# A change to a kernel

A Trainium2 kernel in raw Bass. Each change is traced through the code before it is run; then its result is given, and at the end why.

## The inputs

From the reference program:

~~~python
kernel_name = 'mk_decoder_preln_d4_seqx_r8_0f6668'
~~~

The reference program's inputs, by name, type and shape:

~~~text
x: float32 [64, 64, 128]
ctx_1024: float32 [64, 64, 128]
L0_attn_Wq: float32 [128, 128]
L0_attn_Wk: float32 [128, 128]
L0_attn_Wv: float32 [128, 128]
L0_attn_Wo: float32 [128, 128]
L0_attn_lq1: float32 [8]
L0_attn_lk1: float32 [8]
L0_attn_lq2: float32 [8]
L0_attn_lk2: float32 [8]
L0_attn_ln_g: float32 [16]
L0_attn_ln_b: float32 [16]
L0_ffn_q_node_w: float32 [15, 128]
L0_ffn_q_node_b: float32 [15]
L0_ffn_q_w1: float32 [16, 128, 64]
L0_ffn_q_b1: float32 [16, 64]
L0_ffn_q_w2: float32 [16, 64, 128]
L0_ffn_q_b2: float32 [16, 128]
L0_ffn_k_node_w: float32 [15, 128]
L0_ffn_k_node_b: float32 [15]
L0_ffn_k_w1: float32 [16, 128, 64]
L0_ffn_k_b1: float32 [16, 64]
L0_ffn_k_w2: float32 [16, 64, 128]
L0_ffn_k_b2: float32 [16, 128]
L0_ffn_v_node_w: float32 [15, 128]
L0_ffn_v_node_b: float32 [15]
L0_ffn_v_w1: float32 [16, 128, 64]
L0_ffn_v_b1: float32 [16, 64]
L0_ffn_v_w2: float32 [16, 64, 128]
L0_ffn_v_b2: float32 [16, 128]
L1_attn_Wqkv: float32 [128, 384]
L1_attn_bqkv: float32 [384]
L1_attn_Wout: float32 [128, 128]
L1_attn_bout: float32 [128]
L1_xattn_q_w: float32 [128, 128]
L1_xattn_k_w: float32 [128, 128]
L1_xattn_norm_w: float32 [128]
L1_xattn_gate_w: float32 [128, 128]
L1_xattn_gate_b: float32 [128]
L1_ffn_gate_w: float32 [128, 8]
L1_ffn_gate_b: float32 [8]
L1_ffn_sh_w1: float32 [128, 512]
L1_ffn_sh_b1: float32 [512]
L1_ffn_sh_w2: float32 [512, 128]
L1_ffn_sh_b2: float32 [128]
L1_ffn_ew1: float32 [8, 128, 512]
L1_ffn_eb1: float32 [8, 512]
L1_ffn_ew2: float32 [8, 512, 128]
L1_ffn_eb2: float32 [8, 128]
L2_attn_attention_mask: int32 [4, 512]
L2_attn_Wq: float32 [128, 128]
L2_attn_bq: float32 [128]
L2_attn_Wqa: float32 [128, 128]
L2_attn_bqa: float32 [128]
L2_attn_Wk: float32 [128, 128]
L2_attn_bk: float32 [128]
L2_attn_Wka: float32 [128, 128]
L2_attn_bka: float32 [128]
L2_attn_Wv: float32 [128, 128]
L2_attn_bv: float32 [128]
L2_attn_gamma: float32 [128]
L2_attn_beta: float32 [128]
L2_xattn_wq: float32 [128, 128]
L2_xattn_bq: float32 [128]
L2_xattn_wk: float32 [128, 128]
L2_xattn_bk: float32 [128]
L2_xattn_wv: float32 [128, 128]
L2_xattn_bv: float32 [128]
L2_xattn_wo: float32 [128, 128]
L2_xattn_bo: float32 [128]
L2_ffn_W1: float32 [512, 128]
L2_ffn_b1: float32 [512]
L2_ffn_W2: float32 [128, 512]
L2_ffn_b2: float32 [128]
L3_attn_Wq: float32 [128, 128]
L3_attn_bq: float32 [128]
L3_attn_Wk: float32 [128, 128]
L3_attn_bk: float32 [128]
L3_attn_Wv: float32 [128, 128]
L3_attn_bv: float32 [128]
L3_attn_Wo: float32 [128, 128]
L3_attn_bo: float32 [128]
L3_attn_gamma: float32 [128]
L3_attn_beta: float32 [128]
L3_attn_rel_bias: float32 [16, 32, 32]
L3_xattn_wq: float32 [4, 32, 32]
L3_xattn_wk: float32 [4, 32, 32]
L3_xattn_wv: float32 [4, 32, 32]
L3_xattn_bq: float32 [128]
L3_xattn_bk: float32 [128]
L3_xattn_bv: float32 [128]
L3_ffn_wr: float32 [8, 128]
L3_ffn_w1: float32 [8, 128, 512]
L3_ffn_b1: float32 [8, 512]
L3_ffn_w2: float32 [8, 512, 128]
L3_ffn_b2: float32 [8, 128]
~~~

## The kernel

This version passes the check below. Parts that the changes do not touch are left out, as marked.

~~~python
from contextlib import ExitStack
import concourse.bass as bass
from concourse import mybir
F32 = mybir.dt.float32
BF16 = mybir.dt.bfloat16
ALU = mybir.AluOpType
ACT = mybir.ActivationFunctionType
AX = mybir.AxisListType
P = 128
NB, SL = 64, 64
NT = NB * SL // P
GT = 4
NG = NT // GT
GN = GT * P
NH = 16
# ... lines 16 to 18 left out
LN_EPS = 1e-5
# ... lines 20 to 24 left out
ROWS = ["a1_bv", "a1_bo", "x1_gb", "x1_nw", "a2_bq", "a2_bk", "a2_bv", "a2_bqa", "a2_bka",
# ... lines 26 to 28 left out
        self.sem, self.per = sem, per
    def after(self, g, k=None):
        return g * self.per + (self.per if k is None else k)
class Chain:
    def __init__(self, sem, per):
        self.sem, self.per, self.k, self.base = sem, per, 0, 0
    def link(self, eng, ins, g=0):
        ins.then_inc(self.sem, 1)
        self.k += 1
        eng.wait_ge(self.sem, g * self.per + self.base + self.k)
# ... lines 39 to 44 left out
        self.sem, self.k, self.dyn = sem, 0, 0
    def link(self, eng, ins, g=None):
        ins.then_inc(self.sem, 1)
        self.k += 1
        eng.wait_ge(self.sem, self.dyn + self.k)
    def enter(self, i, per):
        self.dyn, self.per, self.start = i * per, per, self.k
    def leave(self, n):
        assert self.k - self.start == self.per, (self.k - self.start, self.per)
        self.k, self.dyn = self.start + n * self.per, 0
def pipeline(eng, body, links=None, per=0):
# ... lines 56 to 65 left out
def flat(ap):
    return ap.rearrange("p a b -> p (a b)")
def bc(ap, axis, shape):
    return ap.unsqueeze(axis).to_broadcast(shape)
# ... lines 70 to 72 left out
    def sb(self, name, shape, dt=F32):
        return self.ctx.enter_context(self.nc.sbuf_tensor(f"{self.tag}_{name}", shape, dt))
    def ps(self, name, shape, dt=F32):
        return self.ctx.enter_context(self.nc.psum_tensor(f"{self.tag}_{name}", shape, dt))
    def counter(self, name, per=1):
        s = self.nc.alloc_semaphore(f"{self.tag}_{name}")
        self.sems.append(s)
        return Signal(s, per)
    def links(self, name):
        s = self.nc.alloc_semaphore(f"{self.tag}_{name}")
        self.sems.append(s)
        return Links(s)
    def chain(self, name, per):
        s = self.nc.alloc_semaphore(f"{self.tag}_{name}")
        self.sems.append(s)
        return Chain(s, per)
# ... lines 89 to 92 left out
class Norm:
    LINKS = 3
    def __init__(self, ph, tag="ln", width=1, out=None):
        self.stats = ph.sb(f"{tag}_stats", [P, GT, 6])
        self.mv = ph.sb(f"{tag}_mv", [P, GT, 2])
        self.var = ph.sb(f"{tag}_var", [P, GT])
        self.rstd = ph.sb(f"{tag}_rstd", [P, GT])
        self.xn = out if out is not None else ph.sb(f"{tag}_xn", [P, GT, P])
        self.var_ready = ph.counter(f"{tag}_var_ready")
        self.rstd_ready = ph.counter(f"{tag}_rstd_ready")
        self.xn_ready = ph.counter(f"{tag}_xn_ready")
    def stats_part(self, v, chain, g, src, eps=LN_EPS):
        for t in range(GT):
            last = v.bn_stats(self.stats[:, t, :], src(t))
        chain.link(v, last, g)
        v.memset(self.var[:, :], 0.0)
        for t in range(GT):
            last = v.bn_aggr(self.mv[:, t, :], self.stats[:, t, :])
        chain.link(v, last, g)
        v.tensor_scalar(self.var[:, :], self.mv[:, :, 1], eps, None, ALU.add).then_inc(self.var_ready.sem, 1)
    def pool_part(self, pool, k, g):
        pool.wait_ge(self.var_ready.sem, self.var_ready.after(g))
        pool.tensor_tensor(self.rstd[:, :], self.var[:, :], k.neghalf[:, 0:GT], ALU.pow).then_inc(self.rstd_ready.sem, 1)
    def scale_part(self, v, chain, g, src):
        v.wait_ge(self.rstd_ready.sem, self.rstd_ready.after(g))
        for t in range(GT):
            last = v.tensor_scalar(self.xn[:, t, :], src(t), self.mv[:, t, 0:1], self.rstd[:, t:t + 1],
                                   ALU.subtract, ALU.mult)
        last.then_inc(self.xn_ready.sem, 1)
        v.wait_ge(self.xn_ready.sem, self.xn_ready.after(g))
# ... lines 123 to 138 left out
    ph = Phase(nc, "load")
# ... lines 140 to 152 left out
            act.dma_start(k.ident[:, :], d["ident"]).then_inc(made.sem, 16)
# ... lines 154 to 161 left out
def attention(nc, k, d, tag, q, kk, vv, o=None, kv="self", width=8, qb=None, kb=None, vb=None,
              ob=None, affine=None, bias=False, restricted=False, diff=None):
    ph = Phase(nc, tag)
# ... lines 165 to 167 left out
    stats = ph.sb("stats", [P, GT, 6])
    mv = ph.sb("mv", [P, GT, 2])
    var, rstd = ph.sb("var", [P, GT]), ph.sb("rstd", [P, GT])
    xn = ph.sb("xn", [P, GT, P])
# ... lines 172 to 176 left out
    xT = ph.sb("xT", [P, GT, 192])
# ... lines 178 to 190 left out
    S = ph.ps("S", [P, 2, 2, 512])
    TP = ph.ps("TP", [P, 2, 512])
    AV = ph.ps("AV", [P, 512])
    PJ = ph.ps("PJ", [P, 512])
# ... lines 195 to 198 left out
    var_ready, rstd_ready, xn_ready = ph.counter("var_ready"), ph.counter("rstd_ready"), ph.counter("xn_ready")
    var2_ready, rstd2_ready, xn2_ready = ph.counter("var2_ready"), ph.counter("rstd2_ready"), ph.counter("xn2_ready")
    normed_ready = xn2_ready if affine else xn_ready
    x_turned, xT_ready = ph.counter("x_turned"), ph.counter("xT_ready")
# ... lines 203 to 213 left out
    x_biased, x_updated = ph.counter("x_biased"), ph.counter("x_updated")
    links = ph.links("dve_links")
# ... lines 216 to 238 left out
    with block:
# ... lines 240 to 257 left out
        def _(pool):
# ... lines 259 to 283 left out
            def bias_x(g):
                if ob is not None:
                    xg = k.x[:, GT * g:GT * g + GT, :]
# ... lines 287 to 317 left out
        def _(v):
# ... lines 319 to 402 left out
            def update(g):
                xg = k.x[:, GT * g:GT * g + GT, :]
                if not finishing:
                    v.wait_ge(values_taken.sem, values_taken.after(GT * g + GT - 1))
                    v.tensor_tensor(xg, xg, att[:, g % 2, :, :], ALU.add).then_inc(x_updated.sem, 1)
                    return
                if ob is not None:
                    v.wait_ge(x_biased.sem, x_biased.after(g))
                v.wait_ge(projected.sem, projected.after(g))
                v.tensor_tensor(xg, xg, pj, ALU.add).then_inc(x_updated.sem, 1)
# ... lines 413 to 419 left out
            def take_values(i):
                g, t = i // GT, i % GT
                wide = bc(rs[:, i % 2, :], 2, [P, NH, width])
                if diff:
                    links.link(v, v.tensor_scalar(rs[:, i % 2, 1:NH:2], rs[:, i % 2, 1:NH:2], lam[:, 1:2], None, ALU.mult))
                    ins = v.tensor_tensor(two[:, i % 2, :, :], av[:, :, 0:width], wide, ALU.mult)
                    ins.then_inc(values_taken.sem, 1)
                    v.wait_ge(values_taken.sem, values_taken.after(i))
                    ins = v.tensor_tensor(raw[:, g % 2, 8 * t:8 * t + 8, :], two[:, i % 2, 0:NH:2, :], two[:, i % 2, 1:NH:2, :], ALU.add)
# ... lines 429 to 530 left out
        def _(act):
# ... lines 532 to 534 left out
            def take_x(n):
                act.wait_ge(x_turned.sem, x_turned.after(n))
                for lo, hi, w in ((0, 128, 128), (128, 192, 64)):
                    if cross and lo:
                        continue
                    if affine:
                        last = act.activation(xT[:, :, lo:hi], pj[:, :, 0:w], ACT.Identity, bias=k.col(affine[1]), scale=k.col(affine[0]))
                    else:
                        last = act.copy(xT[:, :, lo:hi], pj[:, :, 0:w])
                last.then_inc(xT_ready.sem, 1)
# ... lines 545 to 619 left out
        def _(pe):
# ... lines 621 to 674 left out
            def turn(i):
                pe.wait_ge(weights.sem, weights.after(i))
                ev = e[:, i % 2, :, :].rearrange("p (a h) j -> p a (h j)", h=2)
                for half in range(2):
                    if i:
                        pe.wait_ge(pT_half.sem, 2 * (i - 1) + half + 1)
                    for n in range(4):
                        last = pe.transpose(TP[:, half, P * n:P * n + P], ev[:, 4 * half + n, :], k.ident[:, :])
                    last.then_inc(turned.sem, 1)
# ... lines 684 to 768 left out
def warping(nc, k, d, tag):
    ph = Phase(nc, tag)
# ... lines 771 to 774 left out
    with ExitStack() as part:
        outer, ph.ctx = ph.ctx, part
        norm = Norm(ph)
        ctxb, sq, ones = ph.sb("ctx", [P, GT, P]), ph.sb("sq", [P, GT, P]), ph.sb("ones", [P, P])
        xT, xsqT, cT = ph.sb("xT", [P, GN]), ph.sb("xsqT", [P, GN]), ph.sb("cT", [P, GN])
# ... lines 780 to 782 left out
        x_transposed, c_transposed = ph.counter("x_transposed"), ph.counter("c_transposed")
        xT_ready, cT_ready, product = ph.counter("xT_ready"), ph.counter("cT_ready"), ph.counter("product")
# ... lines 785 to 787 left out
        chain = ph.chain("dve_chain", 3)
        with nc.Block() as block:
# ... lines 790 to 807 left out
            def _(v):
                v.memset(aa[:, :], 0.0).then_inc(ctx_squared.sem, 1)
                v.memset(dist[:, :, :], 0.0).then_inc(written.sem, 32)
                with v.Fori(0, NG) as g:
                    x_t = lambda t: flat(k.x[:, bass.ds(g * GT + t, 1), :])
# ... lines 813 to 857 left out
        ph.ctx = outer
    nc.clear_and_free_semaphores(ph.sems)
    nc.all_engine_barrier()
    ph.sems = []
    with ExitStack() as part:
        outer, ph.ctx = ph.ctx, part
        D = ph.sb("D", [NB, SL, SL])
        R = ph.sb("R", [NB, SP1, SP1])
# ... lines 866 to 872 left out
        fw, bw, st = ph.chain("forward", 2), ph.chain("backward", 3), ph.chain("steps", 0)
        with nc.Block() as block:
# ... lines 875 to 881 left out
            def _(v):
# ... lines 883 to 887 left out
                with v.Fori(0, SL) as i:
                    row = flat(R[:, bass.ds(i, 1), :])
# ... lines 890 to 912 left out
        ph.ctx = outer
    nc.clear_and_free_semaphores(ph.sems)
    nc.all_engine_barrier()
    ph.sems = []
# ... lines 917 to 921 left out
    with nc.Block() as block:
# ... lines 923 to 948 left out
        def _(v):
            v.memset(OUT[:, 0, 0:1], 0.0).then_inc(added.sem, 2)
            with v.Fori(0, NG // 2) as i:
                for u in range(2):
                    g = i * 2 + u
                    v.wait_ge(aligned.sem, aligned.after(g))
                    xg = k.x[:, bass.ds(g * GT, GT), :]
                    v.tensor_tensor(xg, xg, OUT[:, u, :].rearrange("p (t n) -> p t n", t=GT), ALU.add).then_inc(added.sem, 1)
    ph.close()
def trees(nc, k, d, tag):
    ph = Phase(nc, tag)
    NC = 8
    norm = Norm(ph)
    nodes, nodeb = ph.sb("nodes", [P, 45]), ph.sb("nodeb", [P, 3, 15])
    b1, b2 = ph.sb("b1", [P, 3 * NC]), ph.sb("b2", [96, 3, P])
# ... lines 964 to 969 left out
    xT = ph.sb("xT", [P, GN])
# ... lines 971 to 977 left out
    PJ, H, Y, SC = ph.ps("PJ", [P, 512]), ph.ps("H", [P, 4, 512]), ph.ps("Y", [P, 2, 512]), ph.ps("SC", [P, 512])
    setup_in, cleared = ph.counter("setup_in"), ph.counter("cleared")
    x_transposed, xTn_ready, xT_ready = ph.counter("x_transposed"), ph.counter("xTn_ready"), ph.counter("xT_ready")
    selTn_ready = ph.counter("selTn_ready")
    node_scores, sel_ready, sel_turned = ph.counter("node_scores"), ph.counter("sel_ready"), ph.counter("sel_turned")
    selT_ready, hidden = ph.counter("selT_ready", 2), ph.counter("hidden", 3 * NC)
# ... lines 984 to 987 left out
    values, x_updated = ph.counter("values"), ph.counter("x_updated")
    chain = ph.links("dve_chain")
    SCALE = float(P) ** -0.5
    with nc.Block() as block:
# ... lines 992 to 1003 left out
        def _(v):
            v.wait_ge(setup_in.sem, 80)
            v.wait_ge(cleared.sem, 1)
            def stats(g):
                norm.stats_part(v, chain, g, lambda t: flat(k.x[:, bass.ds(g * GT + t, 1), :]))
            def scale(g):
                norm.scale_part(v, chain, g, lambda t: flat(k.x[:, bass.ds(g * GT + t, 1), :]))
# ... lines 1011 to 1067 left out
        def _(act):
# ... lines 1069 to 1073 left out
            def take_x(g):
                act.wait_ge(xTn_ready.sem, xTn_ready.after(g))
                act.copy(xT[:, :], xTn[:, :]).then_inc(xT_ready.sem, 1)
# ... lines 1077 to 1180 left out
def memory_attention(nc, k, d, tag):
    ph = Phase(nc, tag)
    stats, mv = ph.sb("stats", [P, 2, GT, 6]), ph.sb("mv", [P, 2, GT, 2])
    var = ph.sb("var", [P, 2, 2, GT])
    root, nmr, up = ph.sb("root", [P, 2, 2, GT]), ph.sb("nmr", [P, 2, 2, GT]), ph.sb("up", [P, 2, GT])
    xn, raw = ph.sb("xn", [P, 4, GT, P]), ph.sb("raw", [P, GT, P])
    nv, cv = ph.sb("nv", [P, 4, GT, P + 1]), ph.sb("cv", [P, 4, GT, P + 1])
    mask = ph.sb("mask", [P, 2, SL])
    nT, xT, cT = ph.sb("nT", [P, GN]), ph.sb("xT", [P, GN]), ph.sb("cT", [P, GN])
# ... lines 1190 to 1195 left out
    PJ, TP, AV, S = ph.ps("PJ", [P, 3, 512]), ph.ps("TP", [P, 2, 512]), ph.ps("AV", [P, 2, 512]), ph.ps("S", [P, GT, 2, SL])
    setup_in, cleared = ph.counter("setup_in"), ph.counter("cleared")
    ctx_in = [ph.counter(f"ctx_in{r}", 16) for r in range(4)]
    var_ready, root_ready, nmr_ready = ph.counter("var_ready"), ph.counter("root_ready"), ph.counter("nmr_ready")
    raw_ready, xn_ready, n_ready, x_raised = ph.counter("raw_ready"), ph.counter("xn_ready"), ph.counter("n_ready"), ph.counter("x_raised")
# ... lines 1201 to 1205 left out
    x_updated = ph.counter("x_updated")
    links = ph.links("dve_links")
# ... lines 1208 to 1210 left out
    with nc.Block() as block:
# ... lines 1212 to 1230 left out
        def _(v):
            def link(ins):
                links.link(v, ins)
            def norm(g):
                for t in range(GT):
                    last = v.bn_stats(stats[:, g % 2, t, :], k.x[:, GT * g + t, :])
                link(last)
                for t in range(GT):
                    last = v.bn_aggr(mv[:, g % 2, t, :], stats[:, g % 2, t, :])
                link(last)
                v.tensor_scalar(var[:, g % 2, 0, :], mv[:, g % 2, :, 1], LN_EPS, None, ALU.add)
                v.tensor_scalar(var[:, g % 2, 1, :], mv[:, g % 2, :, 1], 1.0 + 1e-6, 1e-6 * LN_EPS, ALU.mult, ALU.add).then_inc(var_ready.sem, 1)
# ... lines 1243 to 1252 left out
            def shift(g):
# ... lines 1254 to 1258 left out
                v.tensor_tensor(e[:, :, :], sv, bc(nmax[:, :], 2, [P, GT, P]), ALU.subtract).then_inc(shifted.sem, 1)
            def bias_gate(g):
# ... lines 1261 to 1263 left out
                v.tensor_tensor(z[:, :, :], grp(PJ[:, 0, :]), bc(k.row("x1_gb"), 1, [P, GT, P]), ALU.add).then_inc(z_ready.sem, 1)
            def take_values(g):
# ... lines 1266 to 1276 left out
                xg = k.x[:, GT * g:GT * g + GT, :]
                v.scalar_tensor_tensor(xg, hh[:, :, :], 0.5, xg, ALU.mult, ALU.add).then_inc(x_updated.sem, 1)
# ... lines 1279 to 1293 left out
        def _(act):
            def normalize(g):
# ... lines 1296 to 1298 left out
                for t in range(GT):
                    last = act.activation(raw[:, t, :], k.x[:, GT * g + t, :], ACT.Identity,
                                          bias=nmr[:, g % 2, 1, t:t + 1], scale=root[:, g % 2, 1, t:t + 1])
# ... lines 1302 to 1304 left out
                for t in range(GT):
                    last = act.activation(xn[:, g % 4, t, :], k.x[:, GT * g + t, :], ACT.Identity,
                                          bias=nmr[:, g % 2, 0, t:t + 1], scale=root[:, g % 2, 0, t:t + 1])
                last.then_inc(xn_ready.sem, 1)
                act.wait_ge(xn_ready.sem, xn_ready.after(g))
# ... lines 1310 to 1313 left out
            def take_turned(g):
                for n, dst in enumerate((nT, xT, cT)):
# ... lines 1316 to 1321 left out
                    act.copy(dst[:, :], PJ[:, n, :]).then_inc(turned_taken.sem, 1)
            def take_products(g):
                for n, dst in enumerate((qT, kl, km)):
# ... lines 1325 to 1327 left out
                    act.mul(dst[:, :], PJ[:, n, :], float(P) ** -0.5 if n == 0 else 1.0).then_inc(products_taken.sem, 1)
# ... lines 1329 to 1337 left out
            def open_gate(g):
                act.wait_ge(z_ready.sem, z_ready.after(g))
                if g >= 3:
                    act.wait_ge(x_updated.sem, x_updated.after(g - 3))
                act.activation(al[:, g % 3, :, :], z[:, :, :], ACT.Tanh, scale=0.5).then_inc(alpha.sem, 1)
            def take_weights(g):
                for n in range(2):
# ... lines 1345 to 1347 left out
                    act.copy(eT[:, 2 * n:2 * n + 2, :, :].rearrange("p t a j -> p (t a j)"), TP[:, n, :]).then_inc(wT_ready.sem, 1)
# ... lines 1349 to 1363 left out
        def _(pe):
            def turn(g):
                pe.wait_ge(n_ready.sem, n_ready.after(g))
                if g:
                    pe.wait_ge(z_ready.sem, z_ready.after(g - 1))
                    pe.wait_ge(products_taken.sem, products_taken.after(g - 1))
                for t in range(GT):
                    last = pe.transpose(PJ[:, 0, P * t:P * t + P], nv[:, g % 4, t, 0:P], k.ident[:, :])
                last.then_inc(turned.sem, 1)
                pe.wait_ge(xn_ready.sem, xn_ready.after(g))
                for t in range(GT):
                    last = pe.transpose(PJ[:, 1, P * t:P * t + P], xn[:, g % 4, t, :], k.ident[:, :])
                last.then_inc(turned.sem, 1)
                pe.wait_ge(ctx_in[g % 4].sem, ctx_in[g % 4].after(g // 4))
                for t in range(GT):
                    last = pe.transpose(PJ[:, 2, P * t:P * t + P], cv[:, g % 4, t, 0:P], k.ident[:, :])
                last.then_inc(turned.sem, 1)
            def project(g):
                for n, (w, src) in enumerate((("x1_q", nT), ("x1_k", nT), ("x1_k", cT))):
                    pe.wait_ge(turned_taken.sem, turned_taken.after(g, n + 1))
                    pe.matmul(PJ[:, n, :], k.mat(w), src[:, :], start=True, stop=True).then_inc(products.sem, 1)
# ... lines 1385 to 1432 left out
def pooling(nc, k, d, tag):
    ph = Phase(nc, tag)
# ... lines 1435 to 1437 left out
    stats, mv = ph.sb("stats", [P, 2, GT, 6]), ph.sb("mv", [P, 2, GT, 2])
    var, rstd, nmr = ph.sb("var", [P, 2, GT]), ph.sb("rstd", [P, 2, GT]), ph.sb("nmr", [P, 2, GT])
    xn = ph.sb("xn", [P, 2, GT, P])
    hT, qT, mT = ph.sb("hT", [P, GN]), ph.sb("qT", [P, GN]), ph.sb("mT", [P, GN])
# ... lines 1442 to 1445 left out
    QKV, A, B = ph.ps("QKV", [P, 3, 512]), ph.ps("A", [P, 512]), ph.ps("B", [P, 512])
    L, C = ph.ps("L", [P, 2, 512]), ph.ps("C", [P, 512])
    setup_in, bias_ready, scaled_bias = ph.counter("setup_in"), ph.counter("bias_ready"), ph.counter("scaled_bias")
    var_ready, rstd_ready, nmr_ready, xn_ready = (ph.counter(n) for n in ("var_ready", "rstd_ready", "nmr_ready", "xn_ready"))
# ... lines 1450 to 1458 left out
    links = ph.links("dve_links")
# ... lines 1460 to 1462 left out
    with nc.Block() as block:
# ... lines 1464 to 1468 left out
        def _(pool):
            pool.memset(ones[:, :], 1.0).then_inc(bias_ready.sem, 1)
            for g in range(NG):
                pool.wait_ge(var_ready.sem, var_ready.after(g))
                pool.tensor_tensor(rstd[:, g % 2, :], var[:, g % 2, :], k.neghalf[:, 0:GT], ALU.pow).then_inc(rstd_ready.sem, 1)
        @block.vector
        def _(v):
            def link(ins):
                links.link(v, ins)
            def norm(g):
                for t in range(GT):
                    last = v.bn_stats(stats[:, g % 2, t, :], k.x[:, GT * g + t, :])
                link(last)
                for t in range(GT):
                    last = v.bn_aggr(mv[:, g % 2, t, :], stats[:, g % 2, t, :])
                link(last)
                v.tensor_scalar(var[:, g % 2, :], mv[:, g % 2, :, 1], 1.0 + LN_EPS, LN_EPS * LN_EPS, ALU.mult, ALU.add).then_inc(var_ready.sem, 1)
            def shift_mean(g):
                v.wait_ge(rstd_ready.sem, rstd_ready.after(g))
                v.scalar_tensor_tensor(nmr[:, g % 2, :], mv[:, g % 2, :, 0], -1.0, rstd[:, g % 2, :], ALU.mult, ALU.mult).then_inc(nmr_ready.sem, 1)
            def take_qkv(g):
                v.wait_ge(qkv_product.sem, qkv_product.after(g))
                bias = k.rows[:, ROWS.index("a2_bq"):ROWS.index("a2_bq") + 3, :]
                v.tensor_tensor(qkv[:, g % 3, :, :, :], QKV[:, :, :].rearrange("p a (t n) -> p a t n", t=GT),
                                bc(bias, 2, [P, 3, GT, P]), ALU.add).then_inc(qkv_ready.sem, 1)
# ... lines 1494 to 1496 left out
            def weigh(g, n):
                v.wait_ge(weights[n].sem, weights[n].after(g))
                link(v.reciprocal(rs[:, n, g % 2, :], rs[:, n, g % 2, :]))
# ... lines 1500 to 1514 left out
            def finish(g):
                v.wait_ge(sums[1].sem, sums[1].after(g))
                ins = v.scalar_tensor_tensor(tail[:, :, :], grp(C[:, :]), inv[:, 0:1], qkv[:, g % 3, 2, :, :], ALU.mult, ALU.mult)
                ins.then_inc(tail_ready.sem, 1)
                v.wait_ge(tail_ready.sem, tail_ready.after(g))
                xg = k.x[:, GT * g:GT * g + GT, :]
                v.tensor_tensor(xg, xg, tail[:, :, :], ALU.add)
            lbv = lb[:, :, :, :]
            for n, name in enumerate(("a2_bqa", "a2_bka")):
                r = ROWS.index(name)
                last = v.tensor_scalar(lbv[:, n, :, :], bc(k.rows[0:1, r, :], 1, [1, GT, P]), INV, None, ALU.mult)
            last.then_inc(bias_ready.sem, 1)
            v.wait_ge(setup_in.sem, 32)
            for i in steps:
                if within(i):
                    highest(i, 0)
                if within(i + 2):
                    norm(i + 2)
# ... lines 1533 to 1547 left out
        def _(act):
            def normalize(g):
# ... lines 1550 to 1552 left out
                for t in range(GT):
                    last = act.activation(xn[:, g % 2, t, :], k.x[:, GT * g + t, :], ACT.Identity,
                                          bias=nmr[:, g % 2, t:t + 1], scale=rstd[:, g % 2, t:t + 1])
                last.then_inc(xn_ready.sem, 1)
            def take_x(g):
                act.wait_ge(x_turned.sem, x_turned.after(g))
                if g:
                    act.wait_ge(qkv_product.sem, qkv_product.after(g - 1))
                act.activation(hT[:, :], A[:, :], ACT.Identity, bias=k.col("a2_be"), scale=k.col("a2_ga")).then_inc(hT_ready.sem, 1)
# ... lines 1562 to 1571 left out
            def exps(g, n):
# ... lines 1573 to 1575 left out
                for t in range(GT):
                    last = act.activation(e[:, n, t, :], L[:, n, P * t:P * t + P], ACT.Exp, bias=nmax[:, n, g % 2, t:t + 1],
                                          accum_out=rs[:, n, g % 2, t:t + 1])
                last.then_inc(weights[n].sem, 1)
            for i in steps:
                if within(i - 1):
                    take_m(i - 1)
                if within(i + 1):
                    take_x(i + 1)
# ... lines 1585 to 1593 left out
        def _(pe):
# ... lines 1595 to 1602 left out
            def turn_m(g):
                pe.wait_ge(mixed_ready.sem, mixed_ready.after(g))
                for t in range(GT):
                    last = pe.transpose(B[:, P * t:P * t + P], mixed[:, t, :], k.ident[:, :])
                last.then_inc(m_turned.sem, 1)
            def turn_x(g):
                pe.wait_ge(xn_ready.sem, xn_ready.after(g))
                if g:
                    pe.wait_ge(qT_ready.sem, qT_ready.after(g - 1))
                for t in range(GT):
                    last = pe.transpose(A[:, P * t:P * t + P], xn[:, g % 2, t, :], k.ident[:, :])
# ... lines 1614 to 1623 left out
            def turn_q(g):
                pe.wait_ge(qkv_ready.sem, qkv_ready.after(g))
                for t in range(GT):
                    last = pe.transpose(A[:, P * t:P * t + P], qkv[:, g % 3, 0, t, :], k.ident[:, :])
                last.then_inc(q_turned.sem, 1)
            def total(g, n, where, free):
                pe.wait_ge(summands[n].sem, summands[n].after(g))
                if g or n == 0:
                    if free is not None:
                        pe.wait_ge(*free)
                pe.matmul(where[:, :], tri[:, :], w[:, n, :, :], start=True, stop=True).then_inc(sums[n].sem, 1)
            pe.wait_ge(setup_in.sem, 32)
            pe.wait_ge(bias_ready.sem, 2)
            for i in steps:
                if within(i):
                    make_logits(i, 0, qT, qT_ready, "a2_qa")
                if within(i - 1):
                    turn_m(i - 1)
                if within(i + 1):
                    turn_x(i + 1)
                if within(i - 1):
                    make_logits(i - 1, 1, mT, mT_ready, "a2_ka")
                if within(i + 1):
                    project(i + 1)
                if within(i):
                    total(i, 0, B, (mT_ready.sem, mT_ready.after(i - 1)) if i else None)
                if within(i + 1):
                    turn_q(i + 1)
                if within(i - 1):
                    total(i - 1, 1, C, (tail_ready.sem, tail_ready.after(i - 2)) if i >= 2 else None)
# ... lines 1654 to 1670 stand in the diff
        def _(sp):
            sp.dma_start(flat(w[:, :, :]), d["f2_w"]).then_inc(setup_in.sem, 16)
            sp.dma_start(b1[:, :], d["f2_b1"]).then_inc(setup_in.sem, 16)
# ... lines 1674 to 1743 stand in the diff
    E, F = 8, 4
    CAP = max(8, int(max(1, NB * SL * 2 // E) * 1.25))
    BT, NBAT = 8, NT // 8
    BLK = 256
    NBLK = 2 * NB * SL // BLK + E - 1
    RX, RY, RWT, RR = (8 if shared else 4), 3, 4, 6
    if shared:
        groups = [(None, None, 2) for _ in range(NBLK)]
    else:
        groups = [(e, lo, min(4, CAP // P - lo)) for e in range(E) for lo in range(0, CAP // P, 4)]
    NGR = len(groups)
    GW = max(n for _, _, n in groups)
    slots, back = k.slots[tag], k.back[tag]
    WR = d["f1_ew"].shape[1]
    router, rb = ph.sb("router", [P, E]), ph.sb("rb", [P, E])
    tri, ones = ph.sb("tri", [P, P]), ph.sb("ones", [P, P])
    rev, first, ids = ph.sb("rev", [P, E]), ph.sb("first", [P, E]), ph.sb("ids", [P, 2, NT])
    stats, mv = ph.sb("stats", [P, NT, 6]), ph.sb("mv", [P, NT, 2])
    var, rstd = ph.sb("var", [P, NT]), ph.sb("rstd", [P, NT])
    payf = ph.sb("pay", [P, 2 * NT * RW])
    pay = payf[:, :].rearrange("p (c t n) -> p c t n", c=2, t=NT)
    got = payf[:, 0:2 * NT * P].rearrange("p (t n) -> p t n", t=NT)
    lg, eq = ph.sb("lg", [P, 2, NT, E]), ph.sb("eq", [P, 2, NT, E])
    oh, at = ph.sb("oh", [P, 2, NT, E]), ph.sb("at", [P, 2, NT, E])
    sel, v0 = ph.sb("sel", [P, NT, E]), ph.sb("v0", [P, NT, E])
    cnt, before = ph.sb("cnt", [P, NBAT, E]), ph.sb("before", [P, NBAT + 1, BT, E])
    top, key = ph.sb("top", [P, 2, NT]), ph.sb("key", [P, 2, NT])
# ... lines 1771 to 1775 left out
    row = ph.sb("row", [P, RR, GW], mybir.dt.uint32)
    PJ, LG, H, Y = ph.ps("PJ", [P, 2, 512]), ph.ps("LG", [P, 512]), ph.ps("H", [P, F, 512]), ph.ps("Y", [P, 512])
# ... lines 1778 to 1789 left out
    else:
        xTall = ph.sb("xT", [P, 2, 512])
        w1 = k.moe[:, 0:E * 512].rearrange("p (e n) -> p e n", e=E)
        w2 = k.moe[:, E * 512:2 * E * 512].rearrange("p (e c n) -> p e c n", e=E, c=F)
        b1, b2r = ph.sb("b1", [P, E * F]), ph.sb("b2r", [P, E, P])
    setup_in, late_in, ones_made = ph.counter("setup_in"), ph.counter("late_in"), ph.counter("ones_made")
    links = ph.links("dve_links")
    var_ready, rstd_ready = ph.counter("var_ready"), ph.counter("rstd_ready")
    xn_ready, copied = ph.counter("xn_ready"), ph.counter("copied")
    x_turned, xT_ready, logits = ph.counter("x_turned", 2), ph.counter("xT_ready", 2), ph.counter("logits")
# ... lines 1800 to 1804 left out
    xs_turned, xsT_ready, hidden, h_ready = ph.counter("xs_turned"), ph.counter("xsT_ready"), ph.counter("hidden", F), ph.counter("h_ready", F)
# ... lines 1806 to 1816 left out
    W = BT * E
    def sent_after(i):
        return 16 * sum(n for j, (_, _, n) in enumerate(groups) if j % RY == i % RY and j <= i)
    def weights(i):
        if not shared:
            e = groups[i][0]
            return w1[:, e, :], w2[:, e, :, :], b1[:, F * e:F * e + F], b2r[:, e, :]
# ... lines 1824 to 1826 left out
    def hid(i, c, n):
        return H[:, c, 0:P * n]
    with nc.Block() as block:
        @block.sync
        def _(sp):
# ... lines 1832 to 1835 left out
            sp.dma_start(first[:, :], d["first"]).then_inc(late_in.sem, 16)
# ... lines 1837 to 1841 left out
            else:
                sp.dma_start(b1[:, :], d[f"{tag}_b1"]).then_inc(late_in.sem, 16)
                sp.dma_start(b2r[:, :, :], d[f"{tag}_b2r"].rearrange("p (e n) -> p e n", e=E)).then_inc(late_in.sem, 16)
            def load_weights(i):
# ... lines 1846 to 1848 left out
                sp.dma_start(wt[:, i % RWT, :], d["f1_ew"][bass.ds(at_w, P), :]).then_inc(wt_in[i % RWT].sem, 16)
            def load_slots(i):
                e, lo, n = groups[i]
                if shared:
                    at_x = sp.value_load(table[0:1, 0, i:i + 1], min_val=0, max_val=E * NB * SL)
                    src = slots[bass.ds(at_x, BLK), :]
# ... lines 1855 to 1880 left out
        def _(pool):
# ... lines 1882 to 1885 left out
            def root(b):
                s = slice(BT * b, BT * b + BT)
                pool.wait_ge(var_ready.sem, var_ready.after(b))
                pool.tensor_tensor(rstd[:, s], var[:, s], k.neghalf[:, 0:BT], ALU.pow).then_inc(rstd_ready.sem, 1)
# ... lines 1890 to 1893 left out
            for b in range(NBAT):
                pool.wait_ge(slot_ready.sem, slot_ready.after(b))
                pool.wait_ge(copied.sem, copied.after(b))
                for c in range(2):
                    for t in range(BT * b, BT * b + BT):
                        pool.indirect_dma_start(out=slots[:, :], out_offset=bass.IndirectOffsetOnAxis(ap=slot[:, c, t:t + 1], axis=0),
# ... lines 1900 to 1902 left out
            for i, (e, lo, n) in enumerate(groups):
                pool.wait_ge(ys_ready.sem, ys_ready.after(i))
                for t in range(n):
                    pool.indirect_dma_start(out=back[:, :], out_offset=bass.IndirectOffsetOnAxis(ap=row[:, i % RR, t:t + 1], axis=0),
                                            in_=ys[:, i % RY, t, :], in_offset=None).then_inc(sent[i % RY].sem, 16)
        @block.vector
        def _(v):
            def link(ins, fill=None):
                ins.then_inc(links.sem, 1)
                links.k += 1
                if fill is not None:
                    fill()
                v.wait_ge(links.sem, links.k)
            def norm_stats(b):
                for t in range(BT * b, BT * b + BT):
                    last = v.bn_stats(stats[:, t, :], k.x[:, t, :])
                link(last)
                for t in range(BT * b, BT * b + BT):
                    last = v.bn_aggr(mv[:, t, :], stats[:, t, :])
                link(last)
                s = slice(BT * b, BT * b + BT)
                v.tensor_scalar(var[:, s], mv[:, s, 1], LN_EPS, None, ALU.add).then_inc(var_ready.sem, 1)
            def scale(b, j):
                if b >= NBAT:
                    return
                if j == 0:
                    v.wait_ge(rstd_ready.sem, rstd_ready.after(b))
                t = BT * b + j
                ins = v.tensor_scalar(pay[:, 0, t, 0:P], k.x[:, t, :], mv[:, t, 0:1], rstd[:, t:t + 1], ALU.subtract, ALU.mult)
                if j == BT - 1:
                    ins.then_inc(xn_ready.sem, 1)
            def choose(b):
# ... lines 1935 to 1938 left out
                ins = v.tensor_tensor(lg[:, 0, s, :], LG[:, 0:W].rearrange("p (t e) -> p t e", e=E), bc(rb[:, :], 1, shape), ALU.add)
                ins.then_inc(logits_taken.sem, 1)
                v.wait_ge(logits_taken.sem, logits_taken.after(b))
                link(v.tensor_reduce(top[:, 0, s], lg[:, 0, s, :], AX.X, ALU.max), lambda: scale(b + 1, 0))
                if shared:
                    v.tensor_tensor(pe_[:, s, :], lg[:, 0, s, :], bc(top[:, 0, s], 2, shape), ALU.subtract).then_inc(gap_ready.sem, 1)
                    scale(b + 1, 1)
                    v.wait_ge(e2_ready.sem, e2_ready.after(b))
                    link(v.tensor_reduce(den[:, s], pe_[:, s, :], AX.X, ALU.add), lambda: scale(b + 1, 2))
                    link(v.reciprocal(den[:, s], den[:, s]), lambda: scale(b + 1, 3))
                    link(v.tensor_tensor(lg[:, 0, s, :], pe_[:, s, :], bc(den[:, s], 2, shape), ALU.mult))
                    link(v.tensor_reduce(top[:, 0, s], lg[:, 0, s, :], AX.X, ALU.max))
                for c in range(2):
                    if c:
                        link(v.tensor_reduce(top[:, 1, s], lg[:, 1, s, :], AX.X, ALU.max), lambda: scale(b + 1, 4))
                        if not shared:
                            v.tensor_tensor(gap[:, s], top[:, 1, s], top[:, 0, s], ALU.subtract).then_inc(gap_ready.sem, 1)
                    early = not shared and c == 0
                    link(v.tensor_tensor(eq[:, c, s, :], lg[:, c, s, :], bc(top[:, c, s], 2, shape), ALU.is_equal),
# ... lines 1958 to 1976 left out
                v.tensor_tensor(before[:, b + 1, :, :], before[:, b, :, :], bc(cnt[:, b, :], 1, shape), ALU.add).then_inc(ones_made.sem, 1)
# ... lines 1978 to 1985 left out
                ins = v.tensor_tensor(v0[:, s, :], Y[:, 0:W].rearrange("p (t e) -> p t e", e=E) if not shared
                                      else H[:, 3, 0:W].rearrange("p (t e) -> p t e", e=E), bc(first[:, :], 1, shape), ALU.add)
                ins.then_inc(places_taken.sem, 1)
# ... lines 1989 to 1996 left out
            def take_shared(n):
                xg = k.x[:, 4 * n:4 * n + 4, :]
                link(v.tensor_tensor(xg, xg, pay[:, 0, 4 * n:4 * n + 4, 0:P], ALU.add))
                v.wait_ge(sh_out.sem, sh_out.after(n))
                ins = v.tensor_tensor(yb[:, :, :], Y[:, :].rearrange("p (t c) -> p t c", c=P), bc(parts(sh)[3], 1, [P, 4, P]), ALU.add)
                ins.then_inc(sh_taken.sem, 1)
# ... lines 2003 to 2037 left out
            def take_x(i):
                e, lo, n = groups[i]
                v.wait_ge(xs_turned.sem, xs_turned.after(i))
                if i >= 2:
                    v.wait_ge(hidden.sem, hidden.after(i - 2))
                v.tensor_copy(xsT[:, i % 2, 0:P * n], PJ[:, i % 2, 0:P * n]).then_inc(xsT_ready.sem, 1)
                if shared:
                    link(v.tensor_scalar(fill[:, i % RR, :], xs[:, i % RX, 0:n, P], float(2 * NB * SL), float(BLK * (i % RY)), ALU.is_ge, ALU.mult))
                    v.tensor_tensor(row[:, i % RR, 0:n], fill[:, i % RR, :], xs[:, i % RX, 0:n, P], ALU.add)
                else:
                    v.tensor_copy(row[:, i % RR, 0:n], xs[:, i % RX, 0:n, P])
            def take_y(i):
# ... lines 2050 to 2052 left out
                ins = v.tensor_tensor(yb[:, 0:n, :], Y[:, 0:P * n].rearrange("p (t c) -> p t c", c=P), bc(weights(i)[3], 1, shape), ALU.add)
                ins.then_inc(y_taken.sem, 1)
# ... lines 2055 to 2057 left out
                v.tensor_tensor(ys[:, i % RY, 0:n, :], yb[:, 0:n, :], bc(xs[:, i % RX, 0:n, P + 1], 2, shape), ALU.mult).then_inc(ys_ready.sem, 1)
# ... lines 2059 to 2071 left out
        def _(act):
            def copy_rows(b):
                act.copy(pay[:, 1, BT * b:BT * b + BT, 0:P], pay[:, 0, BT * b:BT * b + BT, 0:P]).then_inc(copied.sem, 1)
            def take_turned(b):
                for n in range(2):
# ... lines 2077 to 2079 left out
                    act.copy(xTall[:, 2 * b + n if shared else n, :], PJ[:, n, :]).then_inc(xT_ready.sem, 1)
# ... lines 2081 to 2087 left out
            def shared_gelu(n):
                w = parts(sh)
                for c in range(F):
# ... lines 2091 to 2093 left out
                    act.activation(h[:, n % 2, c, :], H[:, c % 2, :], ACT.Gelu_apprx_tanh, bias=w[2][:, c:c + 1]).then_inc(sh_ready.sem, 1)
# ... lines 2095 to 2110 left out
            for i, (e, lo, n) in enumerate(groups):
                if shared:
                    act.wait_ge(wt_in[i % RWT].sem, wt_in[i % RWT].after(i // RWT))
                for c in range(F):
                    act.wait_ge(hidden.sem, hidden.after(i, c + 1))
                    if i >= 2:
                        act.wait_ge(out.sem, out.after(i - 2))
                    act.activation(h[:, i % 2, c, 0:P * n], hid(i, c, n), ACT.Gelu_apprx_tanh, bias=weights(i)[2][:, c:c + 1])\
                        .then_inc(h_ready.sem, 1)
        @block.tensor
        def _(pe):
            def turn_x(b):
                pe.wait_ge(xn_ready.sem, xn_ready.after(b))
                for n in range(2):
                    if b:
                        pe.wait_ge(xT_ready.sem, xT_ready.after(b - 1, n + 1))
# ... lines 2127 to 2129 left out
            def make_logits(b):
                if b:
                    pe.wait_ge(logits_taken.sem, logits_taken.after(b - 1))
                for n in range(2):
                    pe.wait_ge(xT_ready.sem, xT_ready.after(b, n + 1))
# ... lines 2135 to 2188 left out
            def turn(i):
                e, lo, n = groups[i]
                pe.wait_ge(xs_in[i % RX].sem, xs_in[i % RX].after(i // RX))
                if i >= 2:
                    pe.wait_ge(xsT_ready.sem, xsT_ready.after(i - 2))
                for t in range(n):
                    last = pe.transpose(PJ[:, i % 2, P * t:P * t + P], xs[:, i % RX, t, 0:P], k.ident[:, :])
                last.then_inc(xs_turned.sem, 1)
# ... lines 2197 to 2335 left out
        sb = lambda name, shape, dt=F32: ctx.enter_context(nc.sbuf_tensor(name, shape, dt))
# ... lines 2337 to 2340 left out
        k.ident = sb("ident", [P, P])
        k.neghalf = sb("neghalf", [P, 32])
# ... lines 2343 to 2352 left out
        k.row = lambda n: k.rows[:, ROWS.index(n), :]
# ... lines 2354 to 2375 left out
    ph = Phase(nc, "store")
# ... lines 2377 to 2395 left out
~~~

## The check

Each version is built for the chip and then run in the instruction-level simulator with its race detector on. The run must end, and the outputs must be finite and agree with the reference within bounds. A version can fail by a data race, a semaphore race, a deadlock, NaN or inf, wrong values, a read of memory that it has not written, or a refusal by the build. The simulator fills memory that was never written with NaN and refuses most reads of bytes that still belong to an earlier tile. The race detector takes semaphore waits and drains, with what follows from them, as order. Queue order serves between TensorE's matmuls and transposes, except in the row-tile case below; on another engine it does not order a compute instruction's write after an earlier compute instruction's read, whatever the distance. It also counts as data races, when nothing orders them, two engines on one PSUM bank and 32-partition quadrant, reads included; two matmuls from different row tiles of one tiling mode into one bank and quadrant; and two Pool instructions in which different Q7 cores both read or both write the same 16 partitions, the cores being counted from each operand's start partition. A wait on an engine's compute instruction covers its earlier compute instructions. Most reads of SBUF or PSUM bytes last written under another tensor's name are refused, padding included.

## Change 1, to the kernel above

~~~diff
--- before.py
+++ after.py
@@ -1654,17 +1654,20 @@
     ph.close()
 def ternary(nc, k, d, tag):
     ph = Phase(nc, tag)
-    norm = Norm(ph)
     w = ph.sb("w", [P, 2, 512])
     b1, ones = ph.sb("b1", [P, 4]), ph.sb("ones", [P, P])
     ab, gm = ph.sb("ab", [P, 2]), ph.sb("gm", [P, 2])
-    xT, h = ph.sb("xT", [P, GN]), ph.sb("h", [P, 4, GN])
-    PJ, H, Y, G = ph.ps("PJ", [P, 512]), ph.ps("H", [P, 4, 512]), ph.ps("Y", [P, 512]), ph.ps("G", [P, 2])
+    stats, mv = ph.sb("stats", [P, 2, GT, 6]), ph.sb("mv", [P, 2, GT, 2])
+    var, rstd, xn = ph.sb("var", [P, 2, GT]), ph.sb("rstd", [P, 2, GT]), ph.sb("xn", [P, 2, GT, P])
+    xT, h = ph.sb("xT", [P, 2, GN]), ph.sb("h", [P, 2, 4, GN])
+    PJ, H, Y, G = ph.ps("PJ", [P, 512]), ph.ps("H", [P, 4, 512]), ph.ps("Y", [P, 2, 512]), ph.ps("G", [P, 2])
     setup_in, ones_made, abs_ready, gamma_sum, ternary_ready = (ph.counter(n) for n in (
         "setup_in", "ones_made", "abs_ready", "gamma_sum", "ternary_ready"))
-    x_transposed, xT_ready, product, x_updated = (ph.counter(n) for n in ("x_transposed", "xT_ready", "product", "x_updated"))
+    var_ready, rstd_ready, xn_ready = ph.counter("var_ready"), ph.counter("rstd_ready"), ph.counter("xn_ready")
+    x_transposed, xT_ready, product = ph.counter("x_transposed"), ph.counter("xT_ready"), ph.counter("product")
+    bias_added, x_updated = ph.counter("bias_added"), ph.counter("x_updated")
     hidden, h_ready = ph.counter("hidden", 4), ph.counter("h_ready", 4)
-    st, chain = ph.chain("setup_chain", 0), ph.links("dve_chain")
+    links = ph.links("dve_links")
     MAGIC = 1.5 * 2.0 ** 23
     with nc.Block() as block:
         @block.sync
@@ -1674,70 +1677,114 @@
         @block.gpsimd
         def _(pool):
             pool.memset(ones[:, :], 1.0).then_inc(ones_made.sem, 1)
-            with pool.Fori(0, NG) as g:
-                norm.pool_part(pool, k, g)
+            for g in range(NG):
+                pool.wait_ge(var_ready.sem, var_ready.after(g))
+                pool.tensor_tensor(rstd[:, g % 2, :], var[:, g % 2, :], k.neghalf[:, 0:GT], ALU.pow).then_inc(rstd_ready.sem, 1)
         @block.vector
         def _(v):
+            def link(ins):
+                links.link(v, ins)
+            def norm(g):
+                for t in range(GT):
+                    last = v.bn_stats(stats[:, g % 2, t, :], k.x[:, GT * g + t, :])
+                link(last)
+                for t in range(GT):
+                    last = v.bn_aggr(mv[:, g % 2, t, :], stats[:, g % 2, t, :])
+                link(last)
+                v.tensor_scalar(var[:, g % 2, :], mv[:, g % 2, :, 1], LN_EPS, None, ALU.add).then_inc(var_ready.sem, 1)
+            def scale(g):
+                v.wait_ge(rstd_ready.sem, rstd_ready.after(g))
+                if g >= 2:
+                    v.wait_ge(x_transposed.sem, x_transposed.after(g - 2))
+                for t in range(GT):
+                    last = v.tensor_scalar(xn[:, g % 2, t, :], k.x[:, GT * g + t, :], mv[:, g % 2, t, 0:1], rstd[:, g % 2, t:t + 1],
+                                           ALU.subtract, ALU.mult)
+                last.then_inc(xn_ready.sem, 1)
+            def add_bias(g):
+                xg = k.x[:, GT * g:GT * g + GT, :]
+                v.wait_ge(xn_ready.sem, xn_ready.after(g))
+                v.tensor_tensor(xg, xg, bc(k.row("f2_b2"), 1, [P, GT, P]), ALU.add).then_inc(bias_added.sem, 1)
+            def update(g):
+                xg = k.x[:, GT * g:GT * g + GT, :]
+                v.wait_ge(bias_added.sem, bias_added.after(g))
+                v.wait_ge(product.sem, product.after(g))
+                v.tensor_tensor(xg, xg, Y[:, g % 2, :].rearrange("p (t n) -> p t n", t=GT), ALU.add).then_inc(x_updated.sem, 1)
+            norm(0)
+            norm(1)
+            scale(0)
             v.wait_ge(setup_in.sem, 32)
             v.tensor_reduce(ab[:, :], w[:, :, :], AX.X, ALU.add, apply_absolute_value=True).then_inc(abs_ready.sem, 1)
+            scale(1)
             v.wait_ge(gamma_sum.sem, 1)
-            st.link(v, v.tensor_scalar(gm[:, :], G[:, :], 1.0 / (P * 512), 1e-5, ALU.mult, ALU.add))
-            st.link(v, v.reciprocal(gm[:, :], gm[:, :]))
+            link(v.tensor_scalar(gm[:, :], G[:, :], 1.0 / (P * 512), 1e-5, ALU.mult, ALU.add))
+            link(v.reciprocal(gm[:, :], gm[:, :]))
             for n in range(2):
-                last = v.tensor_scalar(w[:, n, :], w[:, n, :], gm[:, n:n + 1], MAGIC, ALU.mult, ALU.add)
-            st.link(v, last)
-            st.link(v, v.tensor_scalar(w[:, :, :], w[:, :, :], MAGIC, 1.0, ALU.subtract, ALU.min))
-            v.tensor_scalar(w[:, :, :], w[:, :, :], -1.0, None, ALU.max).then_inc(ternary_ready.sem, 1)
-            v.memset(ab[:, :], 0.0).then_inc(x_updated.sem, 1)
-            def norm_group(g, first):
-                x_t = lambda t: flat(k.x[:, bass.ds(g * GT + t, 1), :])
-                norm.stats_part(v, chain, g, x_t)
-                if not first:
-                    v.wait_ge(x_transposed.sem, x_transposed.after(g - 1))
-                norm.scale_part(v, chain, g, x_t)
-            def update(g):
-                xg = k.x[:, bass.ds(g * GT, GT), :]
-                chain.link(v, v.tensor_tensor(xg, xg, bc(k.row("f2_b2"), 1, [P, GT, P]), ALU.add))
-                v.wait_ge(product.sem, product.after(g))
-                v.tensor_tensor(xg, xg, Y[:, :].rearrange("p (t n) -> p t n", t=GT), ALU.add).then_inc(x_updated.sem, 1)
-                v.wait_ge(x_updated.sem, x_updated.after(g) + 1)
-            norm_group(0, True)
-            with v.Fori(1, NG) as g:
-                chain.enter(g - 1, 3)
-                norm_group(g, False)
-                update(g - 1)
-            chain.leave(NG - 1)
-            update(NG - 1)
+                link(v.tensor_scalar(w[:, n, :], w[:, n, :], gm[:, n:n + 1], MAGIC, ALU.mult, ALU.add))
+                link(v.tensor_scalar(w[:, n, :], w[:, n, :], MAGIC, 1.0, ALU.subtract, ALU.min))
+                v.tensor_scalar(w[:, n, :], w[:, n, :], -1.0, None, ALU.max).then_inc(ternary_ready.sem, 1)
+            for i in range(NG):
+                if i + 2 < NG:
+                    norm(i + 2)
+                add_bias(i)
+                if i + 2 < NG:
+                    scale(i + 2)
+                update(i)
         @block.scalar
         def _(act):
+            def take_x(g):
+                act.wait_ge(x_transposed.sem, x_transposed.after(g))
+                if g >= 2:
+                    act.wait_ge(hidden.sem, hidden.after(g - 2))
+                act.copy(xT[:, g % 2, :], PJ[:, :]).then_inc(xT_ready.sem, 1)
+            take_x(0)
             act.wait_ge(setup_in.sem, 32)
-            with act.Fori(0, NG) as g:
-                act.wait_ge(x_transposed.sem, x_transposed.after(g))
-                act.copy(xT[:, :], PJ[:, :]).then_inc(xT_ready.sem, 1)
+            for g in range(NG):
+                if g + 1 < NG:
+                    take_x(g + 1)
+                if g >= 2:
+                    act.wait_ge(product.sem, product.after(g - 2))
                 for c in range(4):
                     act.wait_ge(hidden.sem, hidden.after(g, c + 1))
-                    act.activation(h[:, c, :], H[:, c, :], ACT.Relu, bias=b1[:, c:c + 1]).then_inc(h_ready.sem, 1)
+                    act.activation(h[:, g % 2, c, :], H[:, c, :], ACT.Relu, bias=b1[:, c:c + 1]).then_inc(h_ready.sem, 1)
         @block.tensor
         def _(pe):
+            def turn(g):
+                pe.wait_ge(xn_ready.sem, xn_ready.after(g))
+                if g:
+                    pe.wait_ge(xT_ready.sem, xT_ready.after(g - 1))
+                for t in range(GT):
+                    last = pe.transpose(PJ[:, P * t:P * t + P], xn[:, g % 2, t, :], k.ident[:, :])
+                last.then_inc(x_transposed.sem, 1)
+            def first_layer(g):
+                pe.wait_ge(xT_ready.sem, xT_ready.after(g))
+                for c in range(4):
+                    if g:
+                        pe.wait_ge(h_ready.sem, h_ready.after(g - 1, c + 1))
+                    pe.matmul(H[:, c, :], w[:, 0, P * c:P * c + P], xT[:, g % 2, :], start=True, stop=True).then_inc(hidden.sem, 1)
+            def second_layer(g):
+                pe.wait_ge(h_ready.sem, h_ready.after(g))
+                if g >= 2:
+                    pe.wait_ge(x_updated.sem, x_updated.after(g - 2))
+                for t in range(GT):
+                    for c in range(4):
+                        last = pe.matmul(Y[:, g % 2, P * t:P * t + P], h[:, g % 2, c, P * t:P * t + P], w[:, 1, P * c:P * c + P],
+                                         start=c == 0, stop=c == 3)
+                last.then_inc(product.sem, 1)
+            turn(0)
             pe.wait_ge(ones_made.sem, 1)
             pe.wait_ge(abs_ready.sem, 1)
             pe.matmul(G[:, :], ones[:, :], ab[:, :], start=True, stop=True).then_inc(gamma_sum.sem, 1)
+            turn(1)
             pe.wait_ge(ternary_ready.sem, 1)
-            with pe.Fori(0, NG) as g:
-                pe.wait_ge(norm.xn_ready.sem, norm.xn_ready.after(g))
-                for t in range(GT):
-                    last = pe.transpose(PJ[:, P * t:P * t + P], norm.xn[:, t, :], k.ident[:, :])
-                last.then_inc(x_transposed.sem, 1)
-                pe.wait_ge(xT_ready.sem, xT_ready.after(g))
-                for c in range(4):
-                    pe.matmul(H[:, c, :], w[:, 0, P * c:P * c + P], xT[:, :], start=True, stop=True).then_inc(hidden.sem, 1)
-                pe.wait_ge(h_ready.sem, h_ready.after(g))
-                pe.wait_ge(x_updated.sem, x_updated.after(g))
-                for t in range(GT):
-                    for c in range(4):
-                        last = pe.matmul(Y[:, P * t:P * t + P], h[:, c, P * t:P * t + P], w[:, 1, P * c:P * c + P],
-                                         start=c == 0, stop=c == 3)
-                last.then_inc(product.sem, 1)
+            first_layer(0)
+            for g in range(NG):
+                if g + 1 < NG:
+                    first_layer(g + 1)
+                if g + 2 < NG:
+                    turn(g + 2)
+                if g == 0:
+                    pe.wait_ge(ternary_ready.sem, 2)
+                second_layer(g)
     ph.close()
 def routed(nc, k, d, tag, shared, store=None):
     ph = Phase(nc, tag)
~~~

### Trace

1. Hunk by hunk.
 - Declarations: `Norm(ph)` goes. `stats, mv, var, rstd, xn` get two slots; `xT` and `h` get two slots; PSUM `Y` becomes `[P, 2, 512]`. New counters are `var_ready, rstd_ready, xn_ready, bias_added`; one `links` replaces `st` and `chain`.
 - Pool: unrolled loop writing `rstd[:, g % 2]`.
 - Vector: norm two groups ahead, `scale`, separate `add_bias` and `update`; ternary weights made per half, `ternary_ready` reaching 2. The `ab` memset that pre-incremented `x_updated` goes.
 - Scalar: `take_x` one group ahead, slotted `xT` and `h`.
 - Tensor: `turn` two ahead, `first_layer` one ahead, `second_layer` into `Y[:, g % 2]`.

2. Sizes. NT = 32, NG = 8, GN = 512. PSUM: `PJ` takes 1 bank, `H` 4, `Y` 2, and `G` 8 bytes in the eighth. That fits 8 banks, and `G` shares its bank with nothing. SBUF grows by `xn` 2 KiB, `xT` 2 KiB, `h` 8 KiB and a few hundred bytes. The phase holds about 30 KiB, less than `payf` plus the other buffers of `routed`, which stands on the same resident tensors.

3. Vector start-up. `norm(0)` links bn_stats (links 1) and bn_aggr (2), then writes `var` slot 0, with `var_ready` 1. `norm(1)` takes links to 4 and `var_ready` to 2. Each read of `stats` or `mv` follows a wait on its writer. Pool pow g waits for g + 1 and writes `rstd[:, g % 2]`; `scale(0)` waits `rstd_ready` 1. Every byte read was written under the new names.

4. Can norm(i + 2) overwrite `mv`, `stats` or `var` while slot i is still being read? At i = 0, `norm(2)` writes `stats` slot 0, whose reader bn_aggr(0) was linked. The link after bn_stats(2) is a wait on Vector that covers `scale(0)`, so bn_aggr(2) may write `mv` slot 0. `var` slot 0 was read by Pool pow 0, and `scale(0)` waited for `rstd_ready` 1. For i = 5, `norm(7)` writes slot 1, last used by group 5; `scale(5)` ran at i = 3 under the same waits. Pool's overwrite of `rstd` slot 0 at g = 2 waits `var_ready` 3, which comes after `scale(0)` on Vector and covers it. All these hazards are ordered.

5. `xn`. `scale(2)` waits `x_transposed` 1, the end of `turn(0)`. `scale(7)` waits `x_transposed.after(5)` = 6. The Vector's own older write of that slot is covered by `add_bias`, which waits `xn_ready` for group g - 2.

6. `k.x` in place. Does `add_bias(i)` change values that the norm still needs? `norm(i)` and `scale(i)` both stand earlier: groups 0 and 1 in start-up, the others at iteration i - 2. The write-after-read on one engine needs a wait, and `v.wait_ge(xn_ready.sem, xn_ready.after(g))` gives it, since a wait on the last `tensor_scalar` covers the four. `update(g)` waits `bias_added` g + 1 before rereading the group. The sum is x + b2 + Y as before. Only one input is in PSUM, as the Trainium skill's PSUM page requires of VectorE. No engine other than Vector reads `k.x` here.

7. Ternary weights. `abs_ready` leads to the `G` matmul and `gamma_sum`, so the reduce has finished reading `w` before it is overwritten. `gm` is linked twice. For n = 0 the scaled write and the subtract/min are linked, then max increments `ternary_ready` to 1; n = 1 likewise to 2. Links total 4 + 2 + 4 = 10 here and 22 at the end. The arithmetic and its order match the removed lines. PE reads `w[:, 0]` after 1 and `w[:, 1]` only in `second_layer`, after `ternary_ready` 2. Vector's writes to half 1 meanwhile touch other bytes than `first_layer` reads.

8. `PJ` and `xT`. `turn(g)` waits `xT_ready` g, so the Scalar read of group g - 1 has finished; Scalar waits `x_transposed` g + 1. `take_x(2)` waits `hidden` 4, all of `first_layer(0)`, before slot 0 is overwritten. `take_x(7)` waits 4 * 6 = 24. No two engines are in the `PJ` bank at once.

9. `H` and `h`. `first_layer(1)` chunk c waits `h_ready` c + 1, the release of exactly that bank; for g = 7 it waits 24 + c + 1. Scalar reads chunk c after `hidden` 4g + c + 1. Neighbouring chunks are in different banks. `h` slot g % 2 is rewritten after `product` g - 1, hence after `second_layer(g - 2)`; `second_layer(g)` waits `h_ready` 4(g + 1). The bias `b1` is read after `setup_in` 32, and `take_x(0)` does not use it.

10. `Y`. `second_layer(2)` waits `x_updated.after(0)` = 1; with the pre-increment gone, group 0's update is that first increment, so the offset agrees. `second_layer(7)` waits 6. While Vector reads bank g % 2, PE can be only in the other one. Within one bank the four t groups each start and stop in turn; a later start clears only bits, per the Trainium skill's PSUM page, and finished columns keep their data.

11. Does the lookahead close a cycle? PE: turn(0), G, turn(1) (needs `xT_ready` 1, given by `take_x(0)` before the setup wait), first_layer(0). At g = 0, first_layer(1) needs `xT_ready` 2 and `h_ready` 1..4; Scalar does take_x(1), then relu(0) from `hidden` 1..4, already issued. turn(2) needs `xn_ready` 3; Vector reaches scale(2) at i = 0 without needing `product`. Then second_layer(0), and update(0) follows. At g = 1, turn(3) needs scale(3), which needs update(0), already supplied. At g = 5, turn(7) needs scale(7) after update(4), whose `product` 5 came at g = 4. At g = 6 only first_layer(7) and second_layer(6) remain; g = 7 finishes. Start-up: Vector waits `gamma_sum` after scale(0) and scale(1), and of Vector's work PE needs only scale(0) and the reduce to reach it. No cycle.

12. Semaphores. Each counter is raised by one compute engine in program order, or by the two setup DMAs waited in full at 32. Every threshold names one increment.

13. Forecast. The riskiest new access is the in-place `add_bias` on a group just read by `scale`; the `xn_ready` wait closes it. Next is the slotted `Y`, closed by `x_updated.after(g - 2)`. Nothing found fails, so a pass is expected.

Verdict before the run: it passes the check (chance of passing: 93 in 100).

### Result

The version passed the check. It also gave the right result on a Trainium2 chip.

## Why change 1 passed

A near version failed with a data race:

~~~text
RaceCondition: Single-core race (core 0)
READ(x) without proper synchronization with prior op WRITE(x) which is DVE instruction #2884, but this READ is only synchronized with DVE instructions through #2882.
Prior Instruction I-15534 : DVE TensorTensor wait:S[f2_xn_ready]>=7 out=[dt.float32@x_set+3072:[[4096, 128], [1, 512]]] in=[dt.float32@x_set+3072:[[4096, 128], [1, 512]], dt.float32@rows_set+1792:[[1920, 128], [0, 4], [1, 128]]] op=AluOpType.add 
[cut]
~~~

From that version to this one:

~~~diff
--- before.py
+++ after.py
@@ -1666,5 +1666,5 @@
     var_ready, rstd_ready, xn_ready = ph.counter("var_ready"), ph.counter("rstd_ready"), ph.counter("xn_ready")
     x_transposed, xT_ready, product = ph.counter("x_transposed"), ph.counter("xT_ready"), ph.counter("product")
-    x_updated = ph.counter("x_updated")
+    bias_added, x_updated = ph.counter("bias_added"), ph.counter("x_updated")
     hidden, h_ready = ph.counter("hidden", 4), ph.counter("h_ready", 4)
     links = ph.links("dve_links")
@@ -1704,7 +1704,8 @@
                 xg = k.x[:, GT * g:GT * g + GT, :]
                 v.wait_ge(xn_ready.sem, xn_ready.after(g))
-                v.tensor_tensor(xg, xg, bc(k.row("f2_b2"), 1, [P, GT, P]), ALU.add)
+                v.tensor_tensor(xg, xg, bc(k.row("f2_b2"), 1, [P, GT, P]), ALU.add).then_inc(bias_added.sem, 1)
             def update(g):
                 xg = k.x[:, GT * g:GT * g + GT, :]
+                v.wait_ge(bias_added.sem, bias_added.after(g))
                 v.wait_ge(product.sem, product.after(g))
                 v.tensor_tensor(xg, xg, Y[:, g % 2, :].rearrange("p (t n) -> p t n", t=GT), ALU.add).then_inc(x_updated.sem, 1)
~~~

The easiest place to break is the in-place pair on one group: `add_bias(g)` writes `xg`, and `update(g)` later reads and rewrites it on the same engine. `v.wait_ge(bias_added.sem, bias_added.after(g))` keeps it right.

The near version lacked that counter and wait. Its message names the bias add on `x_set+3072` (group 6, since 6 × 512 = 3072) with wait `f2_xn_ready>=7` as the prior write, and a later READ synchronized only through DVE #2882, short of #2884. The reader is cut off; likely it is the add in `update(6)`.

Why group 6: for g up to 5, `second_layer(g)` comes after `turn(g + 2)` on PE. That turn waits for `scale(g + 2)`, issued after `add_bias(g)`, so the `product` wait happened to cover the bias write. For g = 6 there is no `scale(8)` or `turn(8)`, so `product` 7 says nothing about `add_bias(6)`.

The deciding rule is the check's: waits and what follows from them order, Vector queue order does not. The Trainium skill's VectorE page agrees that the DRAIN does not make a same-engine read-after-write safe. The write after `scale`'s reads is ordered by the `xn_ready` wait, and reuse of `Y` by `x_updated.after(g - 2)`.

The near version on a chip: not run.

The trace in hindsight. Step 6 decided it: it says that `update(g)` "waits `bias_added` g + 1 before rereading the group", which is exactly the line the near version lacked. It did not notice that `product` alone would cover groups 0 to 5 and leave the last two open. Step 13 ranked the write after `scale`'s reads as riskiest; the near run shows that the reread in `update` was the access that broke.

Recounted: 22 links, `hidden` 24 for `take_x(7)`, `x_updated` 6 for `second_layer(7)`.

Step 2's SBUF comparison rests on left-out lines, namely the resident tensors and `RW`; the build's acceptance settles that the space suffices. The run also settles that the lookahead has no cycle.

To carry over. When an in-place update is split into two Vector instructions around a software pipeline, check the last trips separately: a cross-engine wait that covers the first write only through lookahead work stops covering it once the lookahead is guarded off.
